# A change to a kernel

A Trainium2 kernel in raw Bass. Each change is traced through the code before it is run; then its result is given, and at the end why.

## The inputs

From the reference program:

~~~python
kernel_name = 'mk_adj_resnorm_d2_adj_r2_3b35c4'
~~~

The reference program's inputs, by name, type and shape:

~~~text
x: float32 [8192, 128]
adj: float32 [8192, 8192]
L0_gnn_W: float32 [128, 128]
L1_gnn_W: float32 [128, 256]
L1_gnn_b: float32 [128]
~~~

## The kernel

This version passes the check below. Parts that the changes do not touch are left out, as marked.

~~~python
from contextlib import ExitStack
import numpy as np
import concourse.bass as bass
from concourse import mybir
F32 = mybir.dt.float32
F32R = mybir.dt.float32r
BF16 = mybir.dt.bfloat16
ALU = mybir.AluOpType
ACT = mybir.ActivationFunctionType
X_AXIS = mybir.AxisListType.X
P = 128
N = 8192
D = 128
BLOCK = 1024
NB = N // BLOCK
TPB = BLOCK // P
NT = N // P
GT = 2
GROUPS = TPB // GT
BANK = 512
HALVES = BLOCK // BANK
SPLIT_SLOTS = 2
EXT = 4
EPS = 1e-5
MIN_NORM_SQ = 1e-30
DEN_EPS = 1e-10
CLIP = float(np.float32(1.0) - np.float32(EPS))
ATANH_CLIP = float(np.arctanh(np.float64(np.float32(CLIP))))
SERIES_BELOW = 0.25
SERIES = [1.0 / 15, 1.0 / 13, 1.0 / 11, 1.0 / 9, 1.0 / 7, 1.0 / 5, 1.0 / 3]
CHUNK_TILES = BANK // P
CHUNKS = NT // CHUNK_TILES
SLICES = NT // TPB
QUARTERS = 4
def build(nc, adj_t, x, x_t, w0, w1_t, bias, out):
    with ExitStack() as ctx:
        def sb(name, shape, dt=F32):
            return ctx.enter_context(nc.sbuf_tensor(name, shape, dt))
        def ps(name, shape):
            return ctx.enter_context(nc.psum_tensor(name, shape, F32))
        def sem(name):
            return ctx.enter_context(nc.semaphore(name))
        feats = sb("feats", [P, 2, NT, D])
        partial = sb("partial", [P, NB, BLOCK])
# ... lines 45 to 51 left out
        sums_t = sb("sums_t", [P, BLOCK])
        ext_t = sb("ext_t", [EXT, BLOCK])
        x_res = sb("x_res", [P, TPB, D])
        big_a = sb("big_a", [P, TPB, D])
# ... lines 56 to 62 left out
        ident = sb("ident", [P, P])
        zeros = sb("zeros", [P, P], BF16)
        ext_rows = sb("ext_rows", [P, TPB, EXT])
# ... lines 66 to 70 left out
        p_ext = ps("p_ext", [P, BLOCK])
        p_l1 = ps("p_l1", [P, BLOCK])
        p_misc = ps("p_misc", [P, BLOCK])
        banks = [t[:, h * BANK:(h + 1) * BANK] for t in (p_l0, p_ext, p_l1, p_misc) for h in range(HALVES)]
        misc_rows = p_misc[:].rearrange("p (t d) -> p t d", d=D)
# ... lines 76 to 103 left out
        partial_copied = sem("partial_copied")
        rows_ready = sem("rows_ready")
        ext_read = sem("ext_read")
        mean_ready = sem("mean_ready")
# ... lines 108 to 125 left out
        hn_copied = sem("hn_copied")
        linear_ready = sem("linear_ready")
        linear_read = sem("linear_read")
# ... lines 129 to 132 left out
        y_ready = sem("y_ready")
        y_stored = sem("y_stored")
        y_free = sem("y_free")
        dve_step = sem("dve_step")
        class Steps:
            def __init__(self, base=0):
                self.base, self.n = base, 0
            def done(self, dve, instruction):
                self.n += 1
                instruction.then_inc(dve_step, 1)
                dve.wait_ge(dve_step, self.base + self.n)
        def wide(stat, width=D):
            return stat.unsqueeze(2).to_broadcast([P, stat.shape[1], width])
        def artanh(dve, steps, c, ratio_out, ratio_sem):
            num, den = ratio_out
            steps.done(dve, nc.vector.tensor_scalar(den, c, -1.0, 1.0, ALU.mult, ALU.add))
            steps.done(dve, nc.vector.reciprocal(den, den))
            steps.done(dve, nc.vector.tensor_scalar(num, c, 1.0, None, ALU.add))
            nc.vector.tensor_tensor(num, num, den, ALU.mult).then_inc(ratio_sem, 1)
        def artanh_end(dve, steps, c, log, t1, t2, result):
            steps.done(dve, nc.vector.tensor_tensor(t1, c, c, ALU.mult))
            steps.done(dve, nc.vector.tensor_scalar(t2, t1, SERIES[0], SERIES[1], ALU.mult, ALU.add))
            for coefficient in SERIES[2:] + [1.0]:
                steps.done(dve, nc.vector.tensor_tensor(t2, t2, t1, ALU.mult))
                steps.done(dve, nc.vector.tensor_scalar(t2, t2, coefficient, None, ALU.add))
            steps.done(dve, nc.vector.tensor_tensor(t2, t2, c, ALU.mult))
            steps.done(dve, nc.vector.tensor_scalar(log, log, 0.5, None, ALU.mult))
            steps.done(dve, nc.vector.tensor_tensor(t2, t2, log, ALU.subtract))
            steps.done(dve, nc.vector.tensor_scalar(t1, c, SERIES_BELOW, None, ALU.is_lt))
            steps.done(dve, nc.vector.tensor_tensor(t2, t2, t1, ALU.mult))
            steps.done(dve, nc.vector.tensor_tensor(result, log, t2, ALU.add))
        def refine_root(dve, steps, square, root, t):
            steps.done(dve, nc.vector.reciprocal(t, root))
            steps.done(dve, nc.vector.tensor_tensor(t, t, square, ALU.mult))
            steps.done(dve, nc.vector.tensor_tensor(root, root, t, ALU.add))
            steps.done(dve, nc.vector.tensor_scalar(root, root, 0.5, None, ALU.mult))
        def centre(dve, steps, rows, mean, centred):
            steps.done(dve, nc.vector.tensor_reduce(mean, rows, X_AXIS, ALU.add))
            steps.done(dve, nc.vector.tensor_scalar(mean, mean, 1.0 / D, None, ALU.mult))
            nc.vector.tensor_tensor(rows, rows, wide(mean), ALU.subtract).then_inc(centred, 1)
        def variance(dve, steps, square, var, var_sem):
            steps.done(dve, nc.vector.tensor_reduce(var, square, X_AXIS, ALU.add))
            nc.vector.tensor_scalar(var, var, 1.0 / D, EPS, ALU.mult, ALU.add).then_inc(var_sem, 1)
        def down(top, k):
            return k * -1 + top
        def visit_1a(i, j):
            return i * (2 * NB - 2) + j * 2
        def visit_1b(i, j):
            return i * (2 * NB - 2) + j * 2 + 2 * NB
        def visit_2a(j):
            return j * 2 + 2 * NB * NB
        def visit_2b(u, v):
            return u * (u + 1) + v * 2 + 2 * NB * (NB + 1)
        block = ctx.enter_context(nc.Block())
        @block.sync
        def _(sp):
            x_view = x.rearrange("(t p) d -> p t d", p=P)
            sp.dma_start(w0_sb[:], w0).then_inc(weights_landed, 16)
            for q in range(QUARTERS):
                cols = slice(q * (N // QUARTERS), (q + 1) * (N // QUARTERS))
                tiles = slice(q * (NT // QUARTERS), (q + 1) * (NT // QUARTERS))
                sp.dma_start(x_cols[:, cols], x_t[:, cols]).then_inc(x_cols_landed[q], 16)
                sp.dma_start(x_rows[:, tiles], x_view[:, tiles]).then_inc(x_rows_landed[q], 16)
            sp.dma_start(w1_sb[:], w1_t.rearrange("(c p) o -> p c o", p=P)).then_inc(linear_weights_landed, 16)
            sp.dma_start(bias_sb[:], bias).then_inc(linear_weights_landed, 16)
            def load(i, j, n2):
                for g in range(GROUPS):
                    sp.wait_ge(a_lo_ready, n2 * (TPB // 2) + GT * (g + 1) - TPB)
                    sp.dma_start(raw[:, g], adj_t[i, j, g]).then_inc(raw_landed[g], 16)
            for g in range(GROUPS):
                sp.dma_start(raw[:, g], adj_t[0, 0, g]).then_inc(raw_landed[g], 16)
            with sp.Fori(1, NB) as j:
                load(0, j, visit_1a(0, j))
            with sp.Fori(1, NB) as i:
                with sp.Fori(i, NB) as j:
                    load(i, j, visit_1a(i, j))
                with sp.Fori(0, i) as j:
                    load(i, j, visit_1b(i, j))
            with sp.Fori(0, NB) as j:
                load(0, j, visit_2a(j))
            with sp.Fori(0, NB - 1) as u:
                with sp.Fori(0, u + 1) as v:
                    load(down(NB - 1, u), down(NB - 1, v), visit_2b(u, v))
        @block.gpsimd
        def _(pool):
            nc.gpsimd.memset(ident[:], 0.0).then_inc(ident_zeroed, 1)
            nc.gpsimd.memset(zeros[:], 0.0).then_inc(consts_ready, 1)
            nc.gpsimd.memset(ones_row[:], 1.0).then_inc(consts_ready, 1)
            pool.wait_ge(ident_zeroed, 1)
            nc.gpsimd.affine_select(out=ident[:], in_=ident[:], compare_op=ALU.not_equal, fill=1.0, base=0,
                                    pattern=[[-1, P]], channel_multiplier=1).then_inc(ident_ready, 1)
            for c in range(SLICES):
                if c % (SLICES // QUARTERS) == 0:
                    pool.wait_ge(x_rows_landed[c // (SLICES // QUARTERS)], 16)
                if c >= 2:
                    pool.wait_ge(x_sq_summed, c - 1)
                rows = x_rows[:, c * TPB:(c + 1) * TPB]
                nc.gpsimd.tensor_tensor((y_out, x_res)[c % 2][:], rows, rows, ALU.mult).then_inc(x_squared, 1)
            pool.wait_ge(x_sq_summed, SLICES)
            x_view = x.rearrange("(b t p) d -> b p t d", p=P, t=TPB)
            pool.dma_start(x_res[:], x_view[0]).then_inc(x_res_landed, 16)
            with pool.Fori(1, NB) as i:
                pool.wait_ge(x1_ready, i)
                pool.dma_start(x_res[:], x_view[i]).then_inc(x_res_landed, 16)
            y_view = out.rearrange("(b t p) d -> b p t d", p=P, t=TPB)
            def stage_x1(i):
                nc.gpsimd.tensor_copy(x_res[:], feats[:, 1, bass.ds(i * TPB, TPB)]).then_inc(x1_staged, 1)
            def store(rows, s):
                pool.wait_ge(y_ready, s + 1)
                pool.dma_start(y_view[rows], y_out[:]).then_inc(y_stored, 16)
                pool.wait_ge(y_stored, s * 16 + 16)
                pool.sem_inc(y_free, 1)
            pool.sem_inc(y_free, 1)
            pool.wait_ge(x1_ready, NB)
            stage_x1(0)
            pool.wait_ge(x1t_ready, 1)
            stage_x1(NB - 1)
            store(0, 0)
            with pool.Fori(1, NB - 1) as s:
                pool.wait_ge(x1t_ready, s + 1)
                stage_x1(down(NB - 1, s))
                store(down(NB, s), s)
            store(1, NB - 1)
            pool.wait_ge(y_stored, 16 * NB)
        @block.tensor
        def _(pe):
# ... lines 259 to 262 left out
            for c in range(CHUNKS):
# ... lines 264 to 267 left out
                for t in range(CHUNK_TILES):
                    mm = pe.matmul(banks[c % len(banks)][:, t * D:(t + 1) * D],
                                   x_cols[:, (c * CHUNK_TILES + t) * P:(c * CHUNK_TILES + t + 1) * P],
                                   w0_sb[:], start=True, stop=True)
                mm.then_inc(mx_ready, 1)
            def products(acc, stationary, moving, start):
                for h in range(HALVES):
                    mm = pe.matmul(acc[:, h * BANK:(h + 1) * BANK], stationary,
                                   moving[:, h * BANK:(h + 1) * BANK],
                                   start=start, stop=False, skip_group_check=True)
                return mm
            def visit(n2, layer0, layer1, first0=False, first1=False, late=None):
                for g in range(GROUPS):
                    if late and g == GROUPS - 1:
                        late()
                    s = g % SPLIT_SLOTS
                    group = n2 * (GROUPS // 2) + g
                    pe.wait_ge(f_ready, group * 2 + 2)
                    for t in range(GT):
                        pe.wait_ge(a_lo_ready, group * GT + (t + 1))
                        start = g == 0 and t == 0
                        hi, lo = a_hi[:, s, t], a_lo[:, s, t]
                        if layer0:
                            products(p_l0, f_hi[:, s, 0, t], hi, first0 and start)
                            products(p_l0, f_hi[:, s, 0, t], lo, False)
                            products(p_l0, f_lo[:, s, 0, t], hi, False)
                            products(p_ext, f_ext[:, s, t], hi, first0 and start)
                            mm = products(p_ext, f_ext[:, s, t], lo, False)
                        if layer1:
                            products(p_l1, f_hi[:, s, 1, t], hi, first1 and start)
                            products(p_l1, f_hi[:, s, 1, t], lo, False)
                            mm = products(p_l1, f_lo[:, s, 1, t], hi, False)
                    mm.then_inc(split_slot_free, 1)
            def close():
                pe.matmul(p_l0[:, 0:1], zeros[:, 0:P], zeros[:, 0:1], start=False, stop=False,
                          skip_group_check=True).then_inc(sums_ready, 1)
            def turn_rows(i):
                pe.wait_ge(l0_copied, i + 1)
                pe.wait_ge(ext_copied, i + 1)
                pe.wait_ge(partial_copied, i + 1)
                for t in range(TPB):
                    pe.transpose(misc_rows[:, t], sums_t[:, t * P:(t + 1) * P], ident[:])
                for t in range(TPB):
                    mm = pe.transpose(p_l1[:, t * EXT:(t + 1) * EXT], ext_t[:, t * P:(t + 1) * P],
                                      ident[0:EXT, 0:EXT])
                mm.then_inc(rows_ready, 1)
            pe.wait_ge(mx_copied, CHUNKS)
            visit(0, True, False, first0=True)
            with pe.Fori(1, NB) as j:
                visit(visit_1a(0, j), True, False)
            close()
            turn_rows(0)
            visit(visit_1a(1, 1), True, False, first0=True)
            with pe.Fori(2, NB) as j:
                visit(visit_1a(1, j), True, False)
            visit(visit_1b(1, 0), True, True, first1=True)
            close()
            def known_columns(i):
                pe.wait_ge(ext_read, i)
                visit(visit_1b(i, 0), True, True, first1=True)
                with pe.Fori(1, i) as j:
                    visit(visit_1b(i, j), True, True)
                close()
            with pe.Fori(2, NB - 1) as i:
                turn_rows(i - 1)
                visit(visit_1a(i, i), True, False, first0=True)
                with pe.Fori(i + 1, NB) as j:
                    visit(visit_1a(i, j), True, False)
                known_columns(i)
            i = NB - 1
            turn_rows(i - 1)
            visit(visit_1a(i, i), True, False, first0=True)
            known_columns(i)
            def turn_x1(s):
                pe.wait_ge(hn_copied, s + 1)
                pe.wait_ge(x1_staged, s + 1)
                if not isinstance(s, int) or s > 0:
                    pe.wait_ge(linear_read, s)
                for t in range(TPB):
                    mm = pe.transpose(p_misc[:, t * P:(t + 1) * P], x_res[:, t], ident[:])
                mm.then_inc(x1t_ready, 1)
            def linear(s):
                pe.wait_ge(x1t_copied, s + 1)
                for t in range(TPB):
                    o = misc_rows[:, t]
                    pe.matmul(o, x1_t[:, t * P:(t + 1) * P], w1_sb[:, 0], start=True, stop=False)
                    pe.matmul(o, sums_t[:, t * P:(t + 1) * P], w1_sb[:, 1], start=False, stop=False)
                    mm = pe.matmul(o, ones_row[:], bias_sb[:], start=False, stop=True)
                mm.then_inc(linear_ready, 1)
            turn_rows(NB - 1)
            pe.wait_ge(ext_read, NB)
            pe.wait_ge(linear_weights_landed, 32)
            visit(visit_2a(0), False, True, first1=True)
            with pe.Fori(1, NB) as j:
                visit(visit_2a(j), False, True)
            close()
            turn_x1(0)
            visit(visit_2b(0, 0), False, True, first1=True, late=lambda: linear(0))
            close()
            with pe.Fori(1, NB - 1) as u:
                turn_x1(u)
                visit(visit_2b(u, 0), False, True, first1=True, late=lambda: linear(u))
                with pe.Fori(1, u + 1) as v:
                    visit(visit_2b(u, v), False, True)
                close()
            turn_x1(NB - 1)
            linear(NB - 1)
        @block.scalar
        def _(act):
            per_slice = TPB // CHUNK_TILES
            for c in range(CHUNKS):
                act.wait_ge(mx_ready, c + 1)
                bank = banks[c % len(banks)].rearrange("p (t d) -> p t d", d=D)
                nc.scalar.activation(feats[:, 0, c * CHUNK_TILES:(c + 1) * CHUNK_TILES], bank, ACT.Copy)
                if c >= 2 * per_slice:
                    act.wait_ge(mx_sq_summed, c // per_slice - 1)
                part = c % per_slice * CHUNK_TILES
                nc.scalar.activation((big_a, big_b)[c // per_slice % 2][:, part:part + CHUNK_TILES], bank,
                                     ACT.Square).then_inc(mx_copied, 1)
            act.wait_ge(setup_norms_sq, 1)
            nc.scalar.activation(st0[:, 8:10], st0[:, 0:2], ACT.Sqrt).then_inc(setup_norms, 1)
            act.wait_ge(setup_ratio, 1)
            nc.scalar.activation(st0[:, 2], st0[:, 2], ACT.Ln).then_inc(setup_log, 1)
            act.wait_ge(setup_angle, 1)
            nc.scalar.activation(st0[:, 10], st0[:, 2], ACT.Tanh).then_inc(setup_tanh, 1)
            nc.scalar.activation(st0[:, 11], st0[:, 2], ACT.Exp, scale=-2.0).then_inc(setup_tanh, 1)
            def split(n2, j, g, layer0, layer1, x1_blocks, between):
                s = g % SPLIT_SLOTS
                group = n2 * (GROUPS // 2) + g
                act.wait_ge(split_slot_free, group + 1)
                tiles = bass.ds(j * TPB + g * GT, GT)
                if layer0 and not layer1:
                    act.wait_ge(feats_ready, j + 1)
                    nc.scalar.activation(f_hi[:, s, 0], feats[:, 0, tiles], ACT.Copy).then_inc(f_hi_ready, 1)
                elif layer1 and not layer0:
                    act.wait_ge(x1_ready, x1_blocks)
                    nc.scalar.activation(f_hi[:, s, 1], feats[:, 1, tiles], ACT.Copy).then_inc(f_hi_ready, 1)
                else:
                    act.wait_ge(x1_ready, x1_blocks)
                    nc.scalar.activation(f_hi[:, s], feats[:, :, tiles], ACT.Copy).then_inc(f_hi_ready, 1)
                act.wait_ge(raw_landed[g], n2 * 8 + 16)
                for t in range(GT):
                    nc.scalar.activation(a_hi[:, s, t], raw[:, g, t], ACT.Copy).then_inc(a_hi_ready, 1)
                    if g * GT + t in between:
                        between[g * GT + t]()
            def visit(n2, j, layer0, layer1, between=None, x1_blocks=None):
                for g in range(GROUPS):
                    split(n2, j, g, layer0, layer1, j + 1 if x1_blocks is None else x1_blocks, between or {})
            def copy_l0(i):
                act.wait_ge(sums_ready, i + 1)
                nc.scalar.activation(sums_t[:], p_l0[:], ACT.Copy).then_inc(l0_copied, 1)
            def table(func, result, source, source_ready, result_ready):
                return lambda i: (act.wait_ge(source_ready, i + 1),
                                  nc.scalar.activation(result, source, func).then_inc(result_ready, 1))
            end_0 = {
                3: copy_l0,
                6: table(ACT.Square, big_b[:], big_a[:], mean_ready, mean_squared),
                7: table(ACT.Sqrt, st[:, 4], st[:, 3], mean_norm_sq, mean_norm),
                8: table(ACT.Ln, st[:, 6], st[:, 6], ratio_ready, log_ready),
                10: table(ACT.Sqrt, st[:, 11], st[:, 10], relu_norm_sq, relu_root),
                11: table(ACT.Tanh, st[:, 12], st[:, 11], relu_norm, relu_tanh),
                13: table(ACT.Square, big_b[:], big_a[:], centred0, squared0),
                14: table(ACT.Sqrt, st[:, 15], st[:, 14], var0_ready, std0_ready),
            }
            def part(i, first, end=end_0):
                return {h - first: (lambda f=f: f(i)) for h, f in end.items() if first <= h < first + TPB}
            with act.Fori(0, NB) as j:
                visit(visit_1a(0, j), j, True, False)
            visit(visit_1a(1, 1), 1, True, False, part(0, 0))
            visit(visit_1a(1, 2), 2, True, False, part(0, TPB))
            with act.Fori(3, NB) as j:
                visit(visit_1a(1, j), j, True, False)
            visit(visit_1b(1, 0), 0, True, True)
            def known_columns(i):
                visit(visit_1b(i, 0), 0, True, True, part(i - 1, TPB))
                with act.Fori(1, i) as j:
                    visit(visit_1b(i, j), j, True, True)
            with act.Fori(2, NB - 1) as i:
                visit(visit_1a(i, i), i, True, False, part(i - 1, 0))
                with act.Fori(i + 1, NB) as j:
                    visit(visit_1a(i, j), j, True, False)
                known_columns(i)
            i = NB - 1
            visit(visit_1a(i, i), i, True, False, part(i - 1, 0))
            known_columns(i)
            def copy_x1t(s):
                act.wait_ge(x1t_ready, s + 1)
                nc.scalar.activation(x1_t[:], p_misc[:], ACT.Copy).then_inc(x1t_copied, 1)
            square_1 = table(ACT.Square, big_b[:], big_a[:], centred1, squared1)
            root_1 = table(ACT.Sqrt, st[:, 18], st[:, 17], var1_ready, std1_ready)
            relu_1 = table(ACT.Relu, big_a[:], misc_rows, linear_ready, linear_read)
            visit(visit_2a(0), 0, False, True, part(NB - 1, 0))
            visit(visit_2a(1), 1, False, True, part(NB - 1, TPB))
            with act.Fori(2, NB) as j:
                visit(visit_2a(j), j, False, True)
            visit(visit_2b(0, 0), NB - 1, False, True, {4: lambda: copy_x1t(0)})
            relu_1(0)
            with act.Fori(1, NB - 1) as u:
                visit(visit_2b(u, 0), NB - 1, False, True,
                      {0: lambda: square_1(u - 1), 1: lambda: root_1(u - 1), 4: lambda: copy_x1t(u)},
                      x1_blocks=NB)
                with act.Fori(1, u + 1) as v:
                    visit(visit_2b(u, v), down(NB - 1, v), False, True, x1_blocks=NB)
                relu_1(u)
            square_1(NB - 2)
            root_1(NB - 2)
            copy_x1t(NB - 1)
            relu_1(NB - 1)
            square_1(NB - 1)
            root_1(NB - 1)
        @block.vector
        def _(dve):
            nc.vector.memset(f_ext[:].bitcast(F32), 0.0)
            setup = Steps()
            x_norm_sq, mx_norm_sq, ratio, clipped, t1, t2, scale, g1 = (st0[:, c] for c in range(8))
            x_norm, mx_norm, tanh, q = (st0[:, c] for c in range(8, 12))
# ... lines 484 to 492 left out
            dve.wait_ge(mx_sq_summed, SLICES)
            nc.vector.tensor_scalar(st0[:, 0:2], st0[:, 0:2], MIN_NORM_SQ, None, ALU.max).then_inc(setup_norms_sq, 1)
            dve.wait_ge(setup_norms, 1)
            refine_root(dve, setup, st0[:, 0:2], st0[:, 8:10], st0[:, 2:4])
            setup.done(dve, nc.vector.tensor_scalar(clipped, x_norm, CLIP, None, ALU.min))
            artanh(dve, setup, clipped, (ratio, t1), setup_ratio)
            setup.done(dve, nc.vector.reciprocal(g1, x_norm))
# ... lines 500 to 505 left out
            setup.done(dve, nc.vector.tensor_tensor(scale, scale, tanh, ALU.mult))
            setup.done(dve, nc.vector.tensor_scalar(t1, q, 1.0, None, ALU.add))
            setup.done(dve, nc.vector.reciprocal(t1, t1))
            setup.done(dve, nc.vector.tensor_tensor(t1, t1, t1, ALU.mult))
            setup.done(dve, nc.vector.tensor_scalar(q, q, 4.0, None, ALU.mult))
            setup.done(dve, nc.vector.tensor_tensor(q, q, t1, ALU.mult))
            gamma = t2
            setup.done(dve, nc.vector.tensor_scalar(q, q, EPS, None, ALU.max))
            setup.done(dve, nc.vector.reciprocal(gamma, q))
            setup.done(dve, nc.vector.tensor_scalar(gamma, gamma, 2.0, None, ALU.mult))
            setup.done(dve, nc.vector.tensor_tensor(scale, scale, gamma, ALU.mult))
            setup.done(dve, nc.vector.tensor_scalar(g1, gamma, -1.0, None, ALU.add))
            setup.done(dve, nc.vector.tensor_copy(extras[:, :, 0], g1))
            setup.done(dve, nc.vector.tensor_tensor(extras[:, :, 1], g1, extras[:, :, 0].bitcast(F32), ALU.subtract))
            setup.done(dve, nc.vector.tensor_scalar(extras[:, :, 2], g1, 0.0, 1.0, ALU.mult, ALU.add))
            setup.done(dve, nc.vector.tensor_scalar(extras[:, :, 3], g1, 0.0, None, ALU.mult))
            for j in range(NB):
                tiles = slice(j * TPB, (j + 1) * TPB)
                nc.vector.tensor_tensor(feats[:, 0, tiles], feats[:, 0, tiles], wide(scale[:, tiles]),
                                        ALU.mult).then_inc(feats_ready, 1)
            def split(n2, j, g, layer0, layer1, between):
                s = g % SPLIT_SLOTS
                group = n2 * (GROUPS // 2) + g
                tiles = bass.ds(j * TPB + g * GT, GT)
                dve.wait_ge(f_hi_ready, group + 1)
                which = slice(0 if layer0 else 1, 2 if layer1 else 1)
                for w in range(which.start, which.stop):
                    low = nc.vector.tensor_tensor(f_lo[:, s, w], feats[:, w, tiles],
                                                  f_hi[:, s, w].bitcast(F32), ALU.subtract)
                    if w == which.start:
                        low.then_inc(f_ready, 1 if layer0 else 2)
                if layer0:
                    low = nc.vector.tensor_copy(f_ext[:, s, :, 0:EXT], extras[:, tiles].bitcast(F32))
                    low.then_inc(f_ready, 1)
                for t in range(GT):
                    dve.wait_ge(a_hi_ready, group * GT + (t + 1))
                    nc.vector.tensor_tensor(a_lo[:, s, t], raw[:, g, t], a_hi[:, s, t].bitcast(F32),
                                            ALU.subtract).then_inc(a_lo_ready, 1)
                    if g * GT + t in between:
                        between[g * GT + t]()
            def visit(n2, j, layer0, layer1, between=None):
                for g in range(GROUPS):
                    split(n2, j, g, layer0, layer1, between or {})
            def copy_sums(i, steps):
                layer1 = not isinstance(i, int) or i > 0
                dve.wait_ge(sums_ready, i + 1)
                nc.vector.tensor_copy(ext_t[:], p_ext[0:EXT, :]).then_inc(ext_copied, 1)
                if layer1:
                    nc.vector.tensor_copy(partial[:, i], p_l1[:]).then_inc(partial_copied, 1)
                else:
                    nc.vector.memset(partial[:, i], 0.0).then_inc(partial_copied, 1)
            (den, weight, sign, mean_sq, norm, clipped_0, log, s1, s2, _, relu_sq, relu_root_, tanh_0, mean, var,
             std, mean_1, var_1, std_1, s3) = (st[:, c] for c in range(20))
            def read_ext(i, steps):
                dve.wait_ge(rows_ready, i + 1)
                nc.vector.tensor_copy(ext_rows[:], p_l1[:, 0:TPB * EXT].rearrange("p (t e) -> p t e", e=EXT))\
                    .then_inc(ext_read, 1)
            def two_mean(i, steps):
                dve.wait_ge(ext_read, i + 1)
                steps.done(dve, nc.vector.tensor_tensor(den, ext_rows[:, :, 0], ext_rows[:, :, 1], ALU.add))
                steps.done(dve, nc.vector.tensor_scalar(sign, den, 0.0, None, ALU.is_ge))
                steps.done(dve, nc.vector.tensor_scalar(sign, sign, 2.0, -1.0, ALU.mult, ALU.add))
                steps.done(dve, nc.vector.tensor_tensor(den, den, sign, ALU.mult))
                steps.done(dve, nc.vector.tensor_scalar(den, den, DEN_EPS, None, ALU.max))
                steps.done(dve, nc.vector.tensor_tensor(den, den, sign, ALU.mult))
                steps.done(dve, nc.vector.reciprocal(den, den))
                nc.vector.tensor_tensor(big_a[:], misc_rows, wide(den), ALU.mult).then_inc(mean_ready, 1)
            def mean_length(i, steps):
                dve.wait_ge(mean_squared, i + 1)
                steps.done(dve, nc.vector.tensor_reduce(mean_sq, big_b[:], X_AXIS, ALU.add))
                nc.vector.tensor_scalar(mean_sq, mean_sq, MIN_NORM_SQ, None, ALU.max).then_inc(mean_norm_sq, 1)
            def artanh_begin(i, steps):
                dve.wait_ge(mean_norm, i + 1)
                refine_root(dve, steps, mean_sq, norm, s1)
                steps.done(dve, nc.vector.tensor_scalar(clipped_0, norm, CLIP, None, ALU.min))
                artanh(dve, steps, clipped_0, (log, s1), ratio_ready)
            def artanh_weight(i, steps):
                dve.wait_ge(log_ready, i + 1)
                artanh_end(dve, steps, clipped_0, log, s1, s2, log)
                r = ext_rows[:, :, 2]
                steps.done(dve, nc.vector.tensor_scalar(sign, r, 0.0, None, ALU.is_ge))
                steps.done(dve, nc.vector.tensor_scalar(sign, sign, 2.0, -1.0, ALU.mult, ALU.add))
                steps.done(dve, nc.vector.tensor_tensor(weight, r, sign, ALU.mult))
                steps.done(dve, nc.vector.tensor_tensor(weight, weight, log, ALU.mult))
                steps.done(dve, nc.vector.tensor_scalar(weight, weight, 0.5, ATANH_CLIP, ALU.mult, ALU.min))
                steps.done(dve, nc.vector.reciprocal(s1, norm))
                steps.done(dve, nc.vector.tensor_tensor(weight, weight, s1, ALU.mult))
                steps.done(dve, nc.vector.tensor_tensor(weight, weight, sign, ALU.mult))
            def relu_length(i, steps):
                steps.done(dve, nc.vector.tensor_tensor(big_a[:], big_a[:], wide(weight), ALU.mult))
                steps.done(dve, nc.vector.scalar_tensor_tensor(out=big_b[:], in0=big_a[:], scalar=0.0, in1=big_a[:],
                                                               op0=ALU.max, op1=ALU.mult))
                steps.done(dve, nc.vector.tensor_reduce(relu_sq, big_b[:], X_AXIS, ALU.add))
                nc.vector.tensor_scalar(relu_sq, relu_sq, MIN_NORM_SQ, None, ALU.max).then_inc(relu_norm_sq, 1)
            def relu_root_end(i, steps):
                dve.wait_ge(relu_root, i + 1)
                steps.done(dve, nc.vector.reciprocal(s1, relu_root_))
                steps.done(dve, nc.vector.tensor_tensor(s1, s1, relu_sq, ALU.mult))
                steps.done(dve, nc.vector.tensor_tensor(s1, s1, relu_root_, ALU.add))
                nc.vector.tensor_scalar(relu_root_, s1, 0.5, None, ALU.mult).then_inc(relu_norm, 1)
            def residual_0(i, steps):
                dve.wait_ge(relu_tanh, i + 1)
                steps.done(dve, nc.vector.reciprocal(s1, relu_root_))
                steps.done(dve, nc.vector.tensor_tensor(tanh_0, tanh_0, s1, ALU.mult))
                steps.done(dve, nc.vector.scalar_tensor_tensor(out=big_a[:], in0=big_a[:], scalar=0.0,
                                                               in1=wide(tanh_0), op0=ALU.max, op1=ALU.mult))
                dve.wait_ge(x_res_landed, 16 * i + 16)
                steps.done(dve, nc.vector.tensor_tensor(big_a[:], big_a[:], x_res[:], ALU.add))
            def centre_0(i, steps):
                centre(dve, steps, big_a[:], mean, centred0)
            def variance_0(i, steps):
                dve.wait_ge(squared0, i + 1)
                variance(dve, steps, big_b[:], var, var0_ready)
            def x1_end(i, steps):
                dve.wait_ge(std0_ready, i + 1)
                refine_root(dve, steps, var, std, s1)
                steps.done(dve, nc.vector.reciprocal(s1, std))
                nc.vector.tensor_tensor(feats[:, 1, bass.ds(i * TPB, TPB)], big_a[:], wide(s1), ALU.mult)\
                    .then_inc(x1_ready, 1)
            end_0 = {3: copy_sums, 4: read_ext, 5: two_mean, 6: mean_length, 7: artanh_begin, 8: artanh_weight,
                     9: relu_length, 10: relu_root_end, 11: residual_0, 12: centre_0, 13: variance_0, 14: x1_end}
            POST_STEPS = 62
            END_STEPS = 9
            def part(i, steps, first):
                return {h - first: (lambda f=f: f(i, steps)) for h, f in end_0.items() if first <= h < first + TPB}
            with dve.Fori(0, NB) as j:
                visit(visit_1a(0, j), j, True, False)
            def end_1(i):
                return Steps(POST_STEPS * i + setup.n)
            def check(steps, n):
                assert steps.n == n, (steps.n, n)
            steps = end_1(0)
            visit(visit_1a(1, 1), 1, True, False, part(0, steps, 0))
            visit(visit_1a(1, 2), 2, True, False, part(0, steps, TPB))
            check(steps, POST_STEPS)
            with dve.Fori(3, NB) as j:
                visit(visit_1a(1, j), j, True, False)
            visit(visit_1b(1, 0), 0, True, True)
            def known_columns(i, steps):
                visit(visit_1b(i, 0), 0, True, True, part(i - 1, steps, TPB))
                check(steps, POST_STEPS)
                with dve.Fori(1, i) as j:
                    visit(visit_1b(i, j), j, True, True)
            with dve.Fori(2, NB - 1) as i:
                steps = end_1(i - 1)
                visit(visit_1a(i, i), i, True, False, part(i - 1, steps, 0))
                with dve.Fori(i + 1, NB) as j:
                    visit(visit_1a(i, j), j, True, False)
                known_columns(i, steps)
            i = NB - 1
            steps = end_1(i - 1)
            visit(visit_1a(i, i), i, True, False, part(i - 1, steps, 0))
            known_columns(i, steps)
            def add_sums(i, s):
                dve.wait_ge(sums_ready, NB + s + 1)
                nc.vector.tensor_tensor(sums_t[:], p_l1[:], partial[:, i], ALU.add).then_inc(hn_copied, 1)
            def residual_1(i, s, steps):
                dve.wait_ge(linear_read, s + 1)
                steps.done(dve, nc.vector.tensor_tensor(big_a[:], big_a[:], feats[:, 1, bass.ds(i * TPB, TPB)],
                                                        ALU.add))
                centre(dve, steps, big_a[:], mean_1, centred1)
            def variance_1(s, steps):
                dve.wait_ge(squared1, s + 1)
                variance(dve, steps, big_b[:], var_1, var1_ready)
            def y_end(s, steps):
                dve.wait_ge(std1_ready, s + 1)
                refine_root(dve, steps, var_1, std_1, s3)
                steps.done(dve, nc.vector.reciprocal(s3, std_1))
                dve.wait_ge(y_free, s + 1)
                nc.vector.tensor_tensor(y_out[:], big_a[:], wide(s3), ALU.mult).then_inc(y_ready, 1)
            def end_2(s, n=0):
                steps = Steps(END_STEPS * s + (setup.n + POST_STEPS * NB))
                steps.n = n
                return steps
            RESIDUAL_STEPS = 3
            steps = end_1(NB - 1)
            early = part(NB - 1, steps, 0)
            copy, read = early[3], early.pop(4)
            early[3] = lambda: (copy(), read())
            visit(visit_2a(0), 0, False, True, early)
            visit(visit_2a(1), 1, False, True, part(NB - 1, steps, TPB))
            check(steps, POST_STEPS)
            with dve.Fori(2, NB) as j:
                visit(visit_2a(j), j, False, True)
            visit(visit_2b(0, 0), NB - 1, False, True, {3: lambda: add_sums(0, 0)})
            steps = end_2(0)
            residual_1(0, 0, steps)
            check(steps, RESIDUAL_STEPS)
            with dve.Fori(1, NB - 1) as u:
                steps = end_2(u - 1, RESIDUAL_STEPS)
                visit(visit_2b(u, 0), NB - 1, False, True,
                      {1: lambda: variance_1(u - 1, steps), 2: lambda: y_end(u - 1, steps),
                       3: lambda: add_sums(down(NB, u), u)})
                check(steps, END_STEPS)
                with dve.Fori(1, u + 1) as v:
                    visit(visit_2b(u, v), down(NB - 1, v), False, True)
                steps = end_2(u)
                residual_1(down(NB, u), u, steps)
            steps = end_2(NB - 2, RESIDUAL_STEPS)
            variance_1(NB - 2, steps)
            y_end(NB - 2, steps)
            add_sums(1, NB - 1)
            steps = end_2(NB - 1)
            residual_1(1, NB - 1, steps)
            variance_1(NB - 1, steps)
            y_end(NB - 1, steps)
            check(steps, END_STEPS)
def kernel(x, adj, L0_gnn_W, L1_gnn_W, L1_gnn_b):
    import concourse.bacc as bacc
    from concourse.bass_utils import run_bass_kernel_spmd
    x, adj, w0, w1, b = (np.asarray(a) for a in (x, adj, L0_gnn_W, L1_gnn_W, L1_gnn_b))
    adj_t = adj.reshape(NB, BLOCK, NB, GROUPS, GT, P).transpose(0, 2, 3, 5, 4, 1)
    arrays = {
        "adj_t": np.ascontiguousarray(adj_t),
        "x": np.ascontiguousarray(x),
        "x_t": np.ascontiguousarray(x.T),
        "w0": np.ascontiguousarray(w0),
        "w1_t": np.ascontiguousarray(w1.T),
        "bias": np.ascontiguousarray(b.reshape(1, D)),
    }
    nc = bacc.Bacc("TRN2", target_bir_lowering=False, num_devices=1)
    ins = [nc.dram_tensor(n, a.shape, F32, kind="ExternalInput").ap() for n, a in arrays.items()]
    out = nc.dram_tensor("out", (N, D), F32, kind="ExternalOutput").ap()
    build(nc, *ins, out)
    r = run_bass_kernel_spmd(nc, [arrays], core_ids=[0])
    return r.results[0]["out"]
~~~

## The check

Each version is built for the chip and then run in the instruction-level simulator with its race detector on. The run must end, and the outputs must be finite and agree with the reference within bounds. A version can fail by a data race, a semaphore race, a deadlock, NaN or inf, wrong values, a read of memory that it has not written, or a refusal by the build. The simulator fills memory that was never written with NaN and refuses most reads of bytes that still belong to an earlier tile.

## Change 1, to the kernel above

~~~diff
--- before.py
+++ after.py
@@ -276,10 +276,10 @@
                                    moving[:, h * BANK:(h + 1) * BANK],
                                    start=start, stop=False, skip_group_check=True)
                 return mm
-            def visit(n2, layer0, layer1, first0=False, first1=False, late=None):
+            def visit(n2, layer0, layer1, first0=False, first1=False, between=None):
                 for g in range(GROUPS):
-                    if late and g == GROUPS - 1:
-                        late()
+                    if between and g in between:
+                        between[g]()
                     s = g % SPLIT_SLOTS
                     group = n2 * (GROUPS // 2) + g
                     pe.wait_ge(f_ready, group * 2 + 2)
@@ -303,13 +303,14 @@
                           skip_group_check=True).then_inc(sums_ready, 1)
             def turn_rows(i):
                 pe.wait_ge(l0_copied, i + 1)
+                for t in range(TPB):
+                    pe.transpose(misc_rows[:, t], sums_t[:, t * P:(t + 1) * P], ident[:])
                 pe.wait_ge(ext_copied, i + 1)
+            def turn_ext(i, bank):
                 pe.wait_ge(partial_copied, i + 1)
                 for t in range(TPB):
-                    pe.transpose(misc_rows[:, t], sums_t[:, t * P:(t + 1) * P], ident[:])
-                for t in range(TPB):
-                    mm = pe.transpose(p_l1[:, t * EXT:(t + 1) * EXT], ext_t[:, t * P:(t + 1) * P],
-                                      ident[0:EXT, 0:EXT])
+                    mm = pe.matmul(bank[:, t * EXT:(t + 1) * EXT], ext_t[:, t * P:(t + 1) * P],
+                                   ident[0:EXT, 0:EXT], start=True, stop=True)
                 mm.then_inc(rows_ready, 1)
             pe.wait_ge(mx_copied, CHUNKS)
             visit(0, True, False, first0=True)
@@ -317,7 +318,7 @@
                 visit(visit_1a(0, j), True, False)
             close()
             turn_rows(0)
-            visit(visit_1a(1, 1), True, False, first0=True)
+            visit(visit_1a(1, 1), True, False, first0=True, between={1: lambda: turn_ext(0, p_l1)})
             with pe.Fori(2, NB) as j:
                 visit(visit_1a(1, j), True, False)
             visit(visit_1b(1, 0), True, True, first1=True)
@@ -330,18 +331,19 @@
                 close()
             with pe.Fori(2, NB - 1) as i:
                 turn_rows(i - 1)
-                visit(visit_1a(i, i), True, False, first0=True)
+                visit(visit_1a(i, i), True, False, first0=True, between={1: lambda: turn_ext(i - 1, p_l1)})
                 with pe.Fori(i + 1, NB) as j:
                     visit(visit_1a(i, j), True, False)
                 known_columns(i)
             i = NB - 1
             turn_rows(i - 1)
-            visit(visit_1a(i, i), True, False, first0=True)
+            visit(visit_1a(i, i), True, False, first0=True, between={1: lambda: turn_ext(i - 1, p_l1)})
             known_columns(i)
             def turn_x1(s):
-                pe.wait_ge(hn_copied, s + 1)
                 pe.wait_ge(x1_staged, s + 1)
-                if not isinstance(s, int) or s > 0:
+                if isinstance(s, int) and s == 0:
+                    pe.wait_ge(mean_ready, NB)
+                else:
                     pe.wait_ge(linear_read, s)
                 for t in range(TPB):
                     mm = pe.transpose(p_misc[:, t * P:(t + 1) * P], x_res[:, t], ident[:])
@@ -355,22 +357,25 @@
                     mm = pe.matmul(o, ones_row[:], bias_sb[:], start=False, stop=True)
                 mm.then_inc(linear_ready, 1)
             turn_rows(NB - 1)
-            pe.wait_ge(ext_read, NB)
+            turn_ext(NB - 1, p_ext)
             pe.wait_ge(linear_weights_landed, 32)
             visit(visit_2a(0), False, True, first1=True)
             with pe.Fori(1, NB) as j:
                 visit(visit_2a(j), False, True)
             close()
-            turn_x1(0)
-            visit(visit_2b(0, 0), False, True, first1=True, late=lambda: linear(0))
+            def first_2(u):
+                pe.wait_ge(hn_copied, u + 1)
+                visit(visit_2b(u, 0), False, True, first1=True,
+                      between={1: lambda: turn_x1(u), 3: lambda: linear(u)})
+            first_2(0)
             close()
             with pe.Fori(1, NB - 1) as u:
-                turn_x1(u)
-                visit(visit_2b(u, 0), False, True, first1=True, late=lambda: linear(u))
+                first_2(u)
                 with pe.Fori(1, u + 1) as v:
                     visit(visit_2b(u, v), False, True)
                 close()
             turn_x1(NB - 1)
+            pe.wait_ge(hn_copied, NB)
             linear(NB - 1)
         @block.scalar
         def _(act):
@@ -420,7 +425,7 @@
                 return lambda i: (act.wait_ge(source_ready, i + 1),
                                   nc.scalar.activation(result, source, func).then_inc(result_ready, 1))
             end_0 = {
-                3: copy_l0,
+                1: copy_l0,
                 6: table(ACT.Square, big_b[:], big_a[:], mean_ready, mean_squared),
                 7: table(ACT.Sqrt, st[:, 4], st[:, 3], mean_norm_sq, mean_norm),
                 8: table(ACT.Ln, st[:, 6], st[:, 6], ratio_ready, log_ready),
@@ -460,18 +465,17 @@
             visit(visit_2a(1), 1, False, True, part(NB - 1, TPB))
             with act.Fori(2, NB) as j:
                 visit(visit_2a(j), j, False, True)
-            visit(visit_2b(0, 0), NB - 1, False, True, {4: lambda: copy_x1t(0)})
-            relu_1(0)
+            visit(visit_2b(0, 0), NB - 1, False, True, {3: lambda: copy_x1t(0)})
             with act.Fori(1, NB - 1) as u:
                 visit(visit_2b(u, 0), NB - 1, False, True,
-                      {0: lambda: square_1(u - 1), 1: lambda: root_1(u - 1), 4: lambda: copy_x1t(u)},
-                      x1_blocks=NB)
+                      {0: lambda: relu_1(u - 1), 3: lambda: copy_x1t(u), 5: lambda: square_1(u - 1),
+                       6: lambda: root_1(u - 1)}, x1_blocks=NB)
                 with act.Fori(1, u + 1) as v:
                     visit(visit_2b(u, v), down(NB - 1, v), False, True, x1_blocks=NB)
-                relu_1(u)
+            relu_1(NB - 2)
+            copy_x1t(NB - 1)
             square_1(NB - 2)
             root_1(NB - 2)
-            copy_x1t(NB - 1)
             relu_1(NB - 1)
             square_1(NB - 1)
             root_1(NB - 1)
@@ -519,10 +523,11 @@
             setup.done(dve, nc.vector.tensor_tensor(extras[:, :, 1], g1, extras[:, :, 0].bitcast(F32), ALU.subtract))
             setup.done(dve, nc.vector.tensor_scalar(extras[:, :, 2], g1, 0.0, 1.0, ALU.mult, ALU.add))
             setup.done(dve, nc.vector.tensor_scalar(extras[:, :, 3], g1, 0.0, None, ALU.mult))
-            for j in range(NB):
+            def scale_feats(j):
                 tiles = slice(j * TPB, (j + 1) * TPB)
                 nc.vector.tensor_tensor(feats[:, 0, tiles], feats[:, 0, tiles], wide(scale[:, tiles]),
                                         ALU.mult).then_inc(feats_ready, 1)
+            scale_feats(0)
             def split(n2, j, g, layer0, layer1, between):
                 s = g % SPLIT_SLOTS
                 group = n2 * (GROUPS // 2) + g
@@ -546,19 +551,20 @@
             def visit(n2, j, layer0, layer1, between=None):
                 for g in range(GROUPS):
                     split(n2, j, g, layer0, layer1, between or {})
-            def copy_sums(i, steps):
-                layer1 = not isinstance(i, int) or i > 0
+            def copy_ext(i, steps):
                 dve.wait_ge(sums_ready, i + 1)
                 nc.vector.tensor_copy(ext_t[:], p_ext[0:EXT, :]).then_inc(ext_copied, 1)
-                if layer1:
+            def copy_partial(i, steps):
+                if isinstance(i, int) and i == 0:
+                    nc.vector.memset(partial[:, i], 0.0).then_inc(partial_copied, 1)
+                else:
                     nc.vector.tensor_copy(partial[:, i], p_l1[:]).then_inc(partial_copied, 1)
-                else:
-                    nc.vector.memset(partial[:, i], 0.0).then_inc(partial_copied, 1)
             (den, weight, sign, mean_sq, norm, clipped_0, log, s1, s2, _, relu_sq, relu_root_, tanh_0, mean, var,
              std, mean_1, var_1, std_1, s3) = (st[:, c] for c in range(20))
             def read_ext(i, steps):
                 dve.wait_ge(rows_ready, i + 1)
-                nc.vector.tensor_copy(ext_rows[:], p_l1[:, 0:TPB * EXT].rearrange("p (t e) -> p t e", e=EXT))\
+                bank = p_ext if isinstance(i, int) and i == NB - 1 else p_l1
+                nc.vector.tensor_copy(ext_rows[:], bank[:, 0:TPB * EXT].rearrange("p (t e) -> p t e", e=EXT))\
                     .then_inc(ext_read, 1)
             def two_mean(i, steps):
                 dve.wait_ge(ext_read, i + 1)
@@ -622,13 +628,14 @@
                 steps.done(dve, nc.vector.reciprocal(s1, std))
                 nc.vector.tensor_tensor(feats[:, 1, bass.ds(i * TPB, TPB)], big_a[:], wide(s1), ALU.mult)\
                     .then_inc(x1_ready, 1)
-            end_0 = {3: copy_sums, 4: read_ext, 5: two_mean, 6: mean_length, 7: artanh_begin, 8: artanh_weight,
+            end_0 = {1: copy_ext, 2: copy_partial, 4: read_ext, 5: two_mean, 6: mean_length, 7: artanh_begin, 8: artanh_weight,
                      9: relu_length, 10: relu_root_end, 11: residual_0, 12: centre_0, 13: variance_0, 14: x1_end}
             POST_STEPS = 62
             END_STEPS = 9
             def part(i, steps, first):
                 return {h - first: (lambda f=f: f(i, steps)) for h, f in end_0.items() if first <= h < first + TPB}
-            with dve.Fori(0, NB) as j:
+            visit(0, 0, True, False, {t: (lambda j=t + 1: scale_feats(j)) for t in range(NB - 1)})
+            with dve.Fori(1, NB) as j:
                 visit(visit_1a(0, j), j, True, False)
             def end_1(i):
                 return Steps(POST_STEPS * i + setup.n)
@@ -663,6 +670,7 @@
                 dve.wait_ge(linear_read, s + 1)
                 steps.done(dve, nc.vector.tensor_tensor(big_a[:], big_a[:], feats[:, 1, bass.ds(i * TPB, TPB)],
                                                         ALU.add))
+            def centre_1(steps):
                 centre(dve, steps, big_a[:], mean_1, centred1)
             def variance_1(s, steps):
                 dve.wait_ge(squared1, s + 1)
@@ -677,39 +685,34 @@
                 steps = Steps(END_STEPS * s + (setup.n + POST_STEPS * NB))
                 steps.n = n
                 return steps
-            RESIDUAL_STEPS = 3
             steps = end_1(NB - 1)
-            early = part(NB - 1, steps, 0)
-            copy, read = early[3], early.pop(4)
-            early[3] = lambda: (copy(), read())
-            visit(visit_2a(0), 0, False, True, early)
+            visit(visit_2a(0), 0, False, True, part(NB - 1, steps, 0))
             visit(visit_2a(1), 1, False, True, part(NB - 1, steps, TPB))
             check(steps, POST_STEPS)
             with dve.Fori(2, NB) as j:
                 visit(visit_2a(j), j, False, True)
-            visit(visit_2b(0, 0), NB - 1, False, True, {3: lambda: add_sums(0, 0)})
+            visit(visit_2b(0, 0), NB - 1, False, True, {1: lambda: add_sums(0, 0)})
+            def end_of(i, s, steps):
+                return {2: lambda: residual_1(i, s, steps), 4: lambda: centre_1(steps),
+                        6: lambda: variance_1(s, steps), 7: lambda: y_end(s, steps)}
             steps = end_2(0)
-            residual_1(0, 0, steps)
-            check(steps, RESIDUAL_STEPS)
-            with dve.Fori(1, NB - 1) as u:
-                steps = end_2(u - 1, RESIDUAL_STEPS)
+            visit(visit_2b(1, 0), NB - 1, False, True, {1: lambda: add_sums(NB - 1, 1), **end_of(0, 0, steps)})
+            check(steps, END_STEPS)
+            visit(visit_2b(1, 1), NB - 2, False, True)
+            with dve.Fori(2, NB - 1) as u:
+                steps = end_2(u - 1)
                 visit(visit_2b(u, 0), NB - 1, False, True,
-                      {1: lambda: variance_1(u - 1, steps), 2: lambda: y_end(u - 1, steps),
-                       3: lambda: add_sums(down(NB, u), u)})
+                      {1: lambda: add_sums(down(NB, u), u), **end_of(down(NB + 1, u), u - 1, steps)})
                 check(steps, END_STEPS)
                 with dve.Fori(1, u + 1) as v:
                     visit(visit_2b(u, v), down(NB - 1, v), False, True)
-                steps = end_2(u)
-                residual_1(down(NB, u), u, steps)
-            steps = end_2(NB - 2, RESIDUAL_STEPS)
-            variance_1(NB - 2, steps)
-            y_end(NB - 2, steps)
+            steps = end_2(NB - 2)
             add_sums(1, NB - 1)
-            steps = end_2(NB - 1)
-            residual_1(1, NB - 1, steps)
-            variance_1(NB - 1, steps)
-            y_end(NB - 1, steps)
-            check(steps, END_STEPS)
+            for i, s in ((2, NB - 2), (1, NB - 1)):
+                steps = end_2(s)
+                for f in end_of(i, s, steps).values():
+                    f()
+                check(steps, END_STEPS)
 def kernel(x, adj, L0_gnn_W, L1_gnn_W, L1_gnn_b):
     import concourse.bacc as bacc
     from concourse.bass_utils import run_bass_kernel_spmd
~~~

### Trace

1. The diff, hunk by hunk.
   - PE `visit`: `late` becomes a dict `between` keyed by group.
   - `turn_rows` splits. The transposes of `sums_t` into p_misc now come before the `ext_copied` wait. `turn_ext(i, bank)` waits `partial_copied`, writes 32 columns of p_l1 (p_ext for the last row) by matmul, and increments `rows_ready`.
   - The callers run `turn_ext` before group 1 of the (i,i) visit, and for the last row before visit_2a(0).
   - `turn_x1` drops `hn_copied` and gains `mean_ready` NB for s=0. `first_2` waits `hn_copied`, then runs `turn_x1` at group 1 and `linear` at group 3. The tail waits `hn_copied` NB before `linear(NB-1)`.
   - ACT: `copy_l0` moves from 3 to 1; `relu_1`, `copy_x1t`, `square_1`, `root_1` move, the tail too.
   - DVE: `scale_feats` is spread over visit 0; `copy_sums` splits into `copy_ext` (1) and `copy_partial` (2); `read_ext` picks its bank; `residual_1` splits off `centre_1`; the layer-1 end goes into the next row's first visit, with a new tail.

2. Does the earlier `turn_rows` overwrite p_misc or sums_t too soon? `copy_l0(i)` on ACT follows its own `mean_ready` wait for i-1, so `two_mean(i-1)` has read misc_rows and the older transposes are complete. The wait `l0_copied, i + 1` orders PE behind that. `visit(..., first0=True)` starts p_l0 and p_ext only after both `l0_copied` and `ext_copied`. Closed by those two waits.

3. `turn_ext` on p_l1: the last p_l1 reader is `copy_partial`, and `pe.wait_ge(partial_copied, i + 1)` stands in front. Group 0 of visit (i,i) writes only p_l0 and p_ext. The operands are ext_t [4,128] and ident [4,4], fp32 in SBUF, out [128,4]. That gives ext_t.T, the same values as the transpose. `start=True` clears bits only in p_l1's first bank, where no sum is open. `known_columns` still waits `ext_read, i`. The first row's `visit_1b(1, 0)` needs `x1_ready` 1 through f_ready, which lies after `read_ext(0)`.

4. Can this block? ACT may fill groups 0 and 1 of a visit, since their slots belong to the preceding visit's groups 2 and 3. Tiles 0 to 3 on ACT and DVE therefore do not need the current visit's PE work. `copy_l0` and `copy_ext` at tile 1 and `copy_partial` at tile 2 are reached before PE needs them. `read_ext` at tile 4 needs `turn_ext`, which PE runs before group 1. For the last row, PE waits `partial_copied` 8 before visit_2a(0); DVE's tile 2 is in group 1, reachable. No cycle here.

5. Last row's bank: `turn_ext(NB - 1, p_ext)` after `ext_copied` 8, and `read_ext` selects p_ext for int i=7 only. Layer 0 is over, so nothing rewrites p_ext and the removed `ext_read` NB wait guarded only p_l1. Row 6 is also int but uses p_l1 on both sides. These match.

6. `scale_feats`: `scale_feats(0)` precedes visit 0, and tiles 0 to 6 run blocks 1 to 7. ACT waits `feats_ready, j + 1` before reading block j. DVE's own `f_lo` waits `f_hi_ready` behind that. Eight increments in total, as before.

7. Layer 1, u=0. DVE `add_sums(0,0)` at tile 1 waits `sums_ready` 9: eight row closes plus visit_2a's close. PE then passes `hn_copied` 1, runs group 0, and `turn_x1(0)` behind `mean_ready` 8 and `x1_staged` 1. ACT `copy_x1t(0)` at tile 3 gets x1t_ready 1, and PE `linear(0)` before group 3 gets x1t_copied 1.

8. A middle trip, u=3. ACT tile 0 `relu_1(2)` waits `linear_ready` 3, from visit_2b(2,0). PE's `turn_x1(3)` waits `linear_read` 3 and `x1_staged` 4; the pool reaches that after store s=1, with y_ready 2 given by `y_end(1)` in visit_2b(2,0). DVE runs residual at 2, centre at 4, variance at 6, y_end at 7. ACT runs square at 5 and root at 6, each after issuing the a_hi that DVE needs. Steps are 1 + 2 + 1 + 5 = 9 = END_STEPS. Row of s=2 is down(9,3)=6 = down(8,2), matching the pool's store. No deadlock.

9. Who last read big_a before `relu_1(2)` writes it? `y_end(1)`, at DVE tile 7 of visit_2b(2,0). ACT then passes visits (2,1) and (2,2), whose `split_slot_free` waits need PE groups that need f_ready from DVE instructions issued after that `y_end`. So that write is ordered. The same holds after u=6: `relu_1(6)` comes after visits (6,1) to (6,6), while `y_end(5)` was in visit (6,0).

10. sums_t in the loop: `add_sums` for u waits `sums_ready` 8+u+1, a close issued after `linear(u-1)`; the Trainium skill's tensor-engine page says matmuls complete in program order. x1_t: `copy_x1t(u)` follows `relu_1(u-1)`, which waited linear_ready u. Both closed.

11. Tail, with the removed order listed. Before, DVE ran `variance_1(NB - 2)`, `y_end(NB - 2)`, and only then `add_sums(1, NB - 1)`. So hn_copied 8, linear(7) and linear_ready 8 all lay after y_end(6) had been issued. Now DVE runs `add_sums(1, NB - 1)` first, then the four ends of s=6, then those of s=7.
    ACT runs `relu_1(NB - 2)`, `copy_x1t(NB - 1)`, `square_1(NB - 2)`, `root_1(NB - 2)`, `relu_1(NB - 1)`.

12. Is `relu_1(7)`'s write of big_a ordered after `y_end(6)`'s read `nc.vector.tensor_tensor(y_out[:], big_a[:], wide(s3), ALU.mult)`? The only wait of relu_1(7) is `linear_ready` 8. That comes from linear(7), which needs `x1t_copied` 8 (ACT, before square_1(6)), hn_copied 8 (`add_sums`, before residual 6) and x1_staged 8 (pool, after store s=5). None follows y_end(6). ACT's preceding wait is `var1_ready` 7 in root_1(6), which DVE signals before y_end(6).
    After std1_ready 7, DVE still runs four refine steps and a reciprocal, each with its own wait, then waits y_free 7, then reads big_a. ACT meanwhile may go straight from root_1(6) into the Relu that overwrites big_a. Nothing orders the two accesses.

13. Could the engines' own order close it? ACT and DVE are separate queues, and the Trainium skill's overview says engines synchronize only through semaphores. No semaphore covers this pair, so the suspicion stands. The squares stay safe: square_1(7) waits centred1 8, which DVE issues after its variance of s=6.

14. Weighing: the earlier regions are ordered and no cycle or build fault was found. The race on big_a between ACT's last Relu and DVE's `y_end(6)` exists on every schedule as a missing edge; it could also spoil block 2's output, but the race detector should report it first. Expected outcome: failure by a data race in the tail.

Verdict before the run: it fails with a data race (chance of passing: 4 in 100).

### Result

The version failed with a data race.

~~~text
RaceCondition: Single-core race (core 0)
WRITE(big_a) without proper synchronization with prior op READ(big_a) which is DVE instruction #2318, but this WRITE is only synchronized with DVE instructions through #2312.
Prior Instruction I-6393 : DVE TensorTensor wait:S[y_free]>=7 out=[dt.float32@y_out_set:[[1024, 128], [1, 1024]]] in=[dt.float32@big_a_set:[[1024, 128], [1, 1024]], dt.float32@st_set+152:[[160, 128], [1, 8], [0, 128]]] op=AluOpType.mult  update:S[y_ready]++1
Current Instruction I-3892 : ACT Activation wait:S[linear_ready]>=8 out=[dt.float32@big_a_set:[[1024, 128], [1, 1024]]] in=[dt.float32@p_misc_set:[[1024, 128], [1, 1024]], 0, 1, 0] func=ActivationFunctionType.Relu  update:S[linear_read]++1
~~~

## Trying a fix

Step 12 found it: the ACT Relu I-3892, waiting only for linear_ready 8, is relu_1(7), and the DVE read I-6393 (#2318) is y_end(6), beyond the covered #2312. ACT needs y_ready 7, which that read itself posts; DVE's early add_sums can stay.

~~~diff
--- before.py
+++ after.py
@@ -477,4 +477,5 @@
             square_1(NB - 2)
             root_1(NB - 2)
+            act.wait_ge(y_ready, NB - 1)
             relu_1(NB - 1)
             square_1(NB - 1)
~~~

The seventh y_ready increment rides on the read of big_a in y_end(6), so the wait orders the Relu behind it. The new risk is a cycle: y_end(6) needs std1_ready 7, given by root_1(6) ahead of the wait, and y_free 7, given after store 5; neither needs relu_1(7). The eighth increment follows linear_read 8, so it comes after the wait. Earlier trips have whole visits between; a hidden fault elsewhere remains a small risk. Chance of passing: 93 in 100.

The patched version passed the check.

The run confirms that the y_ready wait cures the race, and that the check finds neither a deadlock nor a second fault in the tail; the patched version was not run on a chip. The only order added is the missing one. It gives up the freedom of the last Relu to start before `y_end(6)` has read big_a, which was the fault itself. The early `add_sums(1, NB - 1)` and the rest of change 1 stay, and no other place to mend shows.

## Why change 1 failed

The rule that decides the case is that engines synchronize only through semaphores, as the Trainium skill's overview says; a write on one engine must therefore be ordered by them, directly or through a chain, behind another engine's last read of the old data.

Before the change `y_end(NB - 2, steps)` preceded `add_sums(1, NB - 1)` on DVE, so hn_copied 8 carried that order.

A chip could be harmed, since the Relu may overwrite big_a while y_out for block 2 is still being formed; not run.

The trace in hindsight. Steps 11 and 12 decided it and hold: the first lists the order that the tail lost, the second finds nothing in its place. Step 4 rests partly on left-out lines: the starting count behind `act.wait_ge(split_slot_free, group + 1)` is not printed. The patched version, which adds only one wait, settles for the simulator the doubts about cycles, the p_ext bank for the last row, the matmul by `ident` and the moved `turn_ext`. The trace named no second fault, and the run showed none.

To carry over. When a producer step such as `add_sums` is moved ahead of the last reader of a reused buffer, follow the waits at and before the next writer on the other engine and check that one of them still lies after that reader, in the tail as well as in the loop.
